# A change to a kernel

A Trainium2 kernel in raw Bass. Each change is traced through the code before it is run; then its result is given, and at the end why.

## The inputs

From the reference program:

~~~python
kernel_name = 'mk_conv_preact_d2_conv_nchw512_r4_e65bf3'
~~~

The reference program's inputs, by name, type and shape:

~~~text
x: float32 [32, 128, 56, 56]
L0_conv_w_offset: float32 [3, 1, 3]
L0_conv_w_deform: float32 [1, 1, 3]
L0_conv_b_deform: float32 [1]
L1_conv_k1_w: float32 [64, 128]
L1_conv_k1_b: float32 [64]
L1_conv_k1_g: float32 [64]
L1_conv_k1_be: float32 [64]
L1_conv_k1_m: float32 [64]
L1_conv_k1_v: float32 [64]
L1_conv_k2_w: float32 [64, 64]
L1_conv_k2_b: float32 [64]
L1_conv_k2_g: float32 [64]
L1_conv_k2_be: float32 [64]
L1_conv_k2_m: float32 [64]
L1_conv_k2_v: float32 [64]
L1_conv_q1_w: float32 [64, 128]
L1_conv_q1_b: float32 [64]
L1_conv_q1_g: float32 [64]
L1_conv_q1_be: float32 [64]
L1_conv_q1_m: float32 [64]
L1_conv_q1_v: float32 [64]
L1_conv_q2_w: float32 [64, 64]
L1_conv_q2_b: float32 [64]
L1_conv_q2_g: float32 [64]
L1_conv_q2_be: float32 [64]
L1_conv_q2_m: float32 [64]
L1_conv_q2_v: float32 [64]
L1_conv_v_w: float32 [64, 128]
L1_conv_v_b: float32 [64]
L1_conv_w_w: float32 [128, 64]
L1_conv_w_b: float32 [128]
~~~

## The kernel

This version passes the check below. Parts that the changes do not touch are left out, as marked.

~~~python
from contextlib import ExitStack
import concourse.bass as bass
from concourse import mybir
F32 = mybir.dt.float32
F32R = mybir.dt.float32r
I32 = mybir.dt.int32
ALU = mybir.AluOpType
ACT = mybir.ActivationFunctionType
AX = mybir.AxisListType
P = 128
NIMG = 32
ROUND = 4
ROUNDS = (NIMG - 4) // ROUND
H = W = 56
HALO = 4
HD = 64
GN = 4
EPS = 1e-5
NEG = -1e30
LN3 = 1.0986122886681098
TAPS = 3
UNITS = 7
STRIPS = 7
SIDE = 8
UPIX = SIDE * SIDE
SPIX = UNITS * UPIX
CHUNKS = 7
BLOCKS = 8
COLUMNS = 7
PROWS = H + 2 * HALO
BPIX = PROWS * SIDE
PAIRS = 4
KEYS = 4 * UPIX
TILES = 25
BATCH = 448
RAWPIX = H * W
RAWS = 4
RING = 5
EPAIRS = (TILES + 1) // 2
ESTRIPS = 4
SCALE, TRANSPOSE, CONTEXT, FINAL = 1, 3, 5, 6
G_SLOT = [-10, -6, -3, 1, 5, 8, 11]
RELU_FIRST = (0, 3)
QUERIES_LATER = (0, 2, 3, 6)
X1_SLOT = [-3, 2, 3, 9, 10, 14, 17]
V_SLOT = [-8, -7, -4, -1, 4, 7, 10]
BLOCK_SLOT = [-14, -13, -10, -9, -6, -5, 4]
CH = dict(aggr=12, p1=12, c1=13, d1=14, p3=15, c3=19, d4=20, a4=21, p4=21, d6=25,
          a6=25, d7=26, p7=26, c4=28, d9=28, p11=31, pw=32, c6=36, d13=37)
FIRST_UP = (3, 3, 2)
CH_OF = {0: dict(CH, d6=22), 1: dict(CH, c1=16, d1=16, p3=17, c3=20, d4=20, d6=29, a6=29, d7=30, p7=30, c4=31, d9=31, p11=33, pw=34)}
STATS_1 = {4: (0,), 5: (1,), 6: (2,), 8: (3,), 10: (4,), 12: (5, 6)}
STATS = {-3: (0,), 2: (1,), 4: (2,), 6: (3,), 8: (4,), 10: (5,), 11: (6,)}
LOAD = 19
STORE = 13
PIECES = 4
AWAKE = {CH["c3"]: 9, CH["c4"]: 5}
CHAIN_READS = ((2, "d1"), (4, "d4"), (13, "d9"), (15, "d13"))
N_DG, N_PG, N_CG, N_AG = 15, 32, 4, 4
def half_tile(h):
    return divmod(h, UNITS)
def last_tile(s):
    return (UNITS * s + UNITS - 1) // 2
def special(t):
    return t < TILES - 1 and half_tile(2 * t)[0] != half_tile(2 * t + 1)[0]
def beyond(h):
    s, u = half_tile(h)
    if s == STRIPS:
        return ()
    parts = ()
    if u == 0:
        parts += ((0, slice(0, 2), slice(0, HALO), slice(0, SIDE)),)
    if u == UNITS - 1:
        parts += ((1, slice(0, 2), slice(HALO, SIDE), slice(0, SIDE)),)
    if s == 0:
# ... lines 76 to 79 left out
def outside(t):
    return beyond(2 * t) + ("lower",) + beyond(2 * t + 1)
KINDS = []
for tile in range(TILES):
    if len(outside(tile)) > 1 and outside(tile) not in KINDS:
        KINDS.append(outside(tile))
class Image:
    def __init__(self, offset, register=None):
        self.offset, self.register = offset, register
    def __add__(self, n):
        return Image(self.offset + n, self.register)
    def exists(self):
        return self.register is not None or 0 <= self.offset < NIMG
    def parity(self):
        return self.offset % 2
    def index(self):
        return self.offset if self.register is None else self.register * ROUND + self.offset
class Event:
    def __init__(self, sem, per, step=1):
        self.sem, self.per, self.step = sem, per, step
        self.before, self.here = 0, 0
    def next(self, n=1):
        self.here += n
        return self.sem
    def count(self, m, k):
        return max(0, m.offset // self.step * self.per + k - self.before)
    def end_part(self, rounds):
        self.before += self.here * rounds
        self.here = 0
def g_slots(m):
    return [at - (FIRST_UP[g] if m.offset == 0 and g < len(FIRST_UP) else 0) for g, at in enumerate(G_SLOT)]
def ch(m):
    return CH_OF.get(m.offset, CH)
def lagged(n, t, lag):
    return (n, t - lag) if t >= lag else (n + -1, t - lag + TILES)
def slots(first, last, drain=0, register=None):
    for o in range(first, last + 1):
        for t in range(TILES):
            yield Image(o, register), t
    for t in range(drain):
        yield Image(last + 1, register), t
def build(nc, x, par, w1, w2, wv, wo, bo, bv, wg, out):
    with ExitStack() as ctx:
        def sb(name, shape, dt=F32):
            return ctx.enter_context(nc.sbuf_tensor(name, shape, dt))
        def sem(name):
            return ctx.enter_context(nc.semaphore(name))
        ident = sb("ident", [P, P])
# ... lines 128 to 177 left out
        eT = sb("eT", [P, ESTRIPS * UNITS * 2 * UPIX])
# ... lines 179 to 191 left out
        ps_s = [ctx.enter_context(nc.psum_tensor(f"ps_s{i}", [P, 512], F32)) for i in range(2)]
        ps_t = [ctx.enter_context(nc.psum_tensor(f"ps_t{i}", [P, 512], F32)) for i in range(2)]
        ps_o = [ctx.enter_context(nc.psum_tensor(f"ps_o{i}", [P, 512], F32)) for i in range(2)]
        ps_p = ctx.enter_context(nc.psum_tensor("ps_p", [P, 512], F32))
        ps_v = ctx.enter_context(nc.psum_tensor("ps_v", [P, 512], F32))
        def strip_of(m, s):
            return raw[:, m.offset % RAWS, :].rearrange(
                "p (r c) -> p r c", c=W)[:, :, SIDE * s:SIDE * (s + 1)]
# ... lines 200 to 209 left out
        v_w = sem("v_w")
        t_w = sem("t_w")
        t_vo = sem("t_vo")
        v_tab = sem("v_tab")
        a_hats = sem("a_hats")
        g_keep = sem("g_keep")
        N_ID = 2
        N_IOTA = N_ID + 1 + 4
        N_BAND = N_IOTA + 3 + 4
        events = []
        def event(name, per, step=1):
            events.append(Event(sem(name), per, step))
            return events[-1]
        x_in = [event("x_in0", 16, 2), event("x_in1", 16, 2)]
        stored = [event("stored0", 16, 2), event("stored1", 16, 2)]
        s_done = event("s_done", TILES)
        z_done = event("z_done", TILES)
        e_done = event("e_done", TILES)
        rz_done = event("rz_done", TILES)
        n_done = event("n_done", TILES)
        t_done = event("t_done", TILES)
        eT_done = event("eT_done", EPAIRS)
        c_done = event("c_done", TILES)
        o_done = event("o_done", STRIPS)
        h_ps = event("h_ps", STRIPS)
        h_done = event("h_done", STRIPS)
        qk_ps = event("qk_ps", STRIPS)
        q_done = event("q_done", STRIPS)
        k_done = event("k_done", STRIPS)
        k_copied = [event("k_copied0", 16 * 10), event("k_copied1", 16 * 3)]
        v_ps = event("v_ps", COLUMNS)
        v_done = event("v_done", COLUMNS)
        v_copied = event("v_copied", 16 * 10)
        xb_done = event("xb_done", COLUMNS)
        x1_done = event("x1_done", STRIPS)
        bs_done = event("bs_done", UNITS)
        dg, pg, cg, ag = event("dg", N_DG), event("pg", N_PG), event("cg", N_CG), event("ag", N_AG)
        K_COPIES = [1, 1, 3, 1, 3, 1, 3]
        def copies(g):
            return 16 * sum(K_COPIES[i] for i in range(g % 2, g + 1, 2))
        def items_at(n, t):
            for m, rel in ((n, t), (n + 1, t - TILES)):
                if m.exists():
                    yield m, rel
        def chain_at(n, t):
            for m, rel in ((n + 1, t + TILES), (n + 2, t), (n + 3, t - TILES)):
                if m.exists():
                    yield m, rel
        D, SQ, VE, R, T0, ROOT, POS, ZS, EX, RG, SQ1, VE1, R1, BM, M1G = (
            0, 1, 2, 3, 4, 5, 6, 9, 10, 12, 15, 16, 17, 18, 20)
        MEAN, VAR, APART = 0, 1, 2
        X_A, X_B, Y_A, Y_B = 24, 28, 32, 36
        def col(c, n=1):
            return g1[:, c:c + n]
        def moment(a, c, n=1):
            return a[:, c:c + n]
        def images(first, last, drain=0, register=None):
            with nc.Block() as block:
                @block.sync
                def _(sp):
                    sp.dma_start(par_s[:], par.rearrange("p (a b) -> p a b", a=2)).then_inc(in_par, 16)
                    sp.dma_start(wg_s[:], wg.partition_broadcast(P)).then_inc(in_wg, 16)
                    def load(m):
                        sp.wait_ge(stored[m.parity()].sem, stored[m.parity()].count(m + -4, 16))
                        sp.wait_ge(x_in[m.parity()].sem, x_in[m.parity()].count(m + -2, 16))
                        if m.offset == 0:
                            for i in range(PIECES):
# ... lines 277 to 282 left out
                        sp.dma_start(raw[:, m.offset % RAWS, :],
                                     x[m.index(), :, :]).then_inc(x_in[m.parity()].next(16), 16)
                    def store(m):
                        sp.wait_ge(o_done.sem, o_done.count(m, STRIPS))
                        sp.dma_start(out[m.index(), :, :],
                                     raw[:, m.offset % RAWS, :]
                                     ).then_inc(stored[m.parity()].next(16), 16)
                    def keys(m, g):
                        copied = k_copied[g % 2]
                        sp.wait_ge(k_done.sem, k_done.count(m, g + 1))
                        sp.wait_ge(copied.sem, copied.count(m, copies(g - 2) if g >= 2 else 0))
                        blocks = slice(g, g + 1 if g < STRIPS - 1 else g + 2)
                        sp.dma_start(kk[HD:P, blocks, 0:BPIX - UPIX],
                                     kk[0:HD, blocks, UPIX:BPIX]).then_inc(copied.next(16), 16)
                        if g >= 2 and g % 2 == 0:
                            s = g - 2
                            sp.dma_start(ksp[0:HD, s // 2, :, :],
                                         kk[0:HD, s:s + 2, BPIX - 2 * UPIX:BPIX]).then_inc(copied.next(16), 16)
                            sp.dma_start(ksp[HD:P, s // 2, :, :],
                                         kk[0:HD, s + 1:s + 3, 0:2 * UPIX]).then_inc(copied.next(16), 16)
                    def values(m, s):
                        sp.wait_ge(v_done.sem, v_done.count(m, min(s + 3, COLUMNS)))
                        sp.wait_ge(v_copied.sem, v_copied.count(m, 32 * (s // 2)))
                        sp.dma_start(v[0:HD, s, :, :], v[HD:P, s - 1, :, :]).then_inc(v_copied.next(16), 16)
                        if s < STRIPS - 2:
                            sp.dma_start(v[HD:P, s, :, :], v[0:HD, s + 1, :, :]).then_inc(v_copied.next(16), 16)
                            return
                        for to in (v[HD:P, s, :, :], v[0:HD, s + 1, :, :]):
                            sp.dma_start(to[:, 0:CHUNKS:2, :], v_last[0:HD, :, :]).then_inc(v_copied.next(16), 16)
                            sp.dma_start(to[:, 1:CHUNKS:2, :], v_last[HD:P, 0:CHUNKS // 2, :]
                                         ).then_inc(v_copied.next(16), 16)
                        sp.dma_start(v[HD:P, s + 1, :, :], v[0:HD, 0, :, :]).then_inc(v_copied.next(16), 16)
                    def slot(n, t):
                        if t == (LOAD if n.offset != -1 else 0) and (n + 3).exists():
                            load(n + 3)
                        for m, rel in items_at(n, t):
                            for g, at in enumerate(g_slots(m)):
                                if rel == at + 2:
                                    keys(m, g)
                            for s in (1, 3, 5):
                                if rel == V_SLOT[min(s + 2, COLUMNS - 1)] + 1:
                                    values(m, s)
                        if t == (STORE if n.exists() else FINAL) and (n + -1).exists():
                            store(n + -1)
                    for n, t in slots(first, last, drain, register):
                        slot(n, t)
                    for transfers in x_in + stored + k_copied + [v_copied]:
                        sp.wait_ge(transfers.sem, transfers.here)
                @block.tensor
                def _(pe):
                    def scores(n, t):
                        s, u = half_tile(2 * t)
                        if special(t):
                            pe.wait_ge(k_copied[0].sem, k_copied[0].count(n, copies(s + 2)))
                            pe.wait_ge(q_done.sem, q_done.count(n, s + 2))
                            window = ksp[:, s // 2, :, :]
                        else:
                            if u < 2:
                                g = min(s + 1, STRIPS - 1)
                                pe.wait_ge(k_copied[g % 2].sem, k_copied[g % 2].count(n, copies(g)))
                                pe.wait_ge(k_copied[(g - 1) % 2].sem, k_copied[(g - 1) % 2].count(n, copies(g - 1)))
                                pe.wait_ge(q_done.sem, q_done.count(n, s + 1))
                            window = kk[:, s:s + 2, UPIX * u:UPIX * (u + 2)]
                        i = (TILES * n.parity() + t) % 2
                        pe.wait_ge(z_done.sem, z_done.count(n, t - 1))
                        nc.tensor.matmul(ps_s[i][:, 0:KEYS].rearrange("p (s h k) -> p h s k", s=2, h=2), qq[:, t, :],
                                         window.rearrange("p h (s k) -> p h s k", s=2),
                                         start=True, stop=True).then_inc(s_done.next(), 1)
                    def transposed(n, t):
                        j = t // 2
                        o = ps_t[(EPAIRS * n.parity() + j) % 2]
                        pe.wait_ge(n_done.sem, n_done.count(n, t + 1))
                        if t % 2 == 0:
                            pe.wait_ge(eT_done.sem, eT_done.count(n, j - 1))
                        base = KEYS * (t % 2)
                        for i in range(2):
                            last = nc.tensor.transpose(
                                o[:, base:base + KEYS].rearrange("p (a s k) -> p s a k", a=2, s=2)[:, i],
                                e[:, t % RING, P * i:P * (i + 1)], ident[:])
                        last.then_inc(t_done.next(), 1)
                    def context(n, t):
                        pe.wait_ge(eT_done.sem, eT_done.count(n, t // 2 + 1))
                        for h in (2 * t, 2 * t + 1):
                            s, u = half_tile(h)
                            if s == STRIPS:
                                continue
                            if u == 0:
                                continue
                            if u == 1:
                                pe.wait_ge(o_done.sem, o_done.count(n, s - 1))
                                if s in (0, 2, 4):
                                    pe.wait_ge(v_done.sem, v_done.count(n, s + 2))
                                else:
                                    pe.wait_ge(v_copied.sem, v_copied.count(n, {1: 32, 3: 64, 5: 160, 6: 160}[s]))
                            o = ps_o[(STRIPS * n.parity() + s) % 2]
                            base = 2 * UNITS * (s % ESTRIPS)
                            last = nc.tensor.matmul(o[:, UPIX * (u - 1):UPIX * (u + 1)], v[:, s, u, :],
                                                    eT[:, UPIX * (base + 2 * u - 1):UPIX * (base + 2 * u + 1)],
                                                    start=(u == 1), stop=False, skip_group_check=True)
                            if u == UNITS - 1:
                                rim = eT[:, UPIX * base:UPIX * (base + 2 * UNITS)].rearrange("p (n k) -> p n k", k=UPIX)
                                last = nc.tensor.matmul(
                                    o[:, 0:SPIX].rearrange("p (n k) -> p n k", k=UPIX)[:, 0:UNITS:UNITS - 1, :],
                                    v[:, s, 0, :], rim[:, 0:2 * UNITS:2 * UNITS - 1, :], start=False, stop=True,
                                    skip_group_check=True)
                        last.then_inc(c_done.next(), 1)
                    def hidden(m, g):
                        if g == 0:
                            pe.wait_ge(pg.sem, pg.count(m, 32))
                        pe.wait_ge(q_done.sem, q_done.count(m, g))
                        pe.wait_ge(k_done.sem, k_done.count(m, g))
                        nc.tensor.matmul(ps_p[:, 0:SPIX].rearrange("p (r c) -> p r c", c=SIDE), w1x[:, m.parity(), :],
                                         strip_of(m, g), start=True, stop=True).then_inc(h_ps.next(), 1)
                    def query_and_key(m, g):
                        pe.wait_ge(h_done.sem, h_done.count(m, g + 1))
                        nc.tensor.matmul(ps_p[:, 0:SPIX], w2T[:], hid[:], start=True,
                                         stop=True).then_inc(qk_ps.next(), 1)
                    def values(m, b):
                        i = b // 2
                        pe.wait_ge(v_done.sem, v_done.count(m, b))
                        pe.wait_ge(xb_done.sem, xb_done.count(m, min(2 * i + 2, COLUMNS)))
                        held = [k for k, at in CHAIN_READS if ch(m + 2)[at] <= V_SLOT[b]]
                        if held and (m + 2).exists():
                            pe.wait_ge(dg.sem, dg.count(m + 2, max(held)))
                        if (m + 1).exists():
# ... lines 408 to 411 left out
                        for j in range(4 if b % 2 == 0 else CHUNKS - 4):
                            pixels = xb[:, i, 4 * (b % 2) + j, :, :].rearrange("p h k -> p (h k)")
                            last = nc.tensor.matmul(ps_v[:, P * j:P * (j + 1)], pixels,
                                                    wvoT[:], start=True, stop=True)
                        last.then_inc(v_ps.next(), 1)
                    def chain(m, at):
                        if at in (ch(m)["c1"], ch(m)["c3"], ch(m)["c4"], ch(m)["c6"]):
# ... lines 419 to 430 left out
                        if at == ch(m)["c3"]:
                            pe.wait_ge(pg.sem, pg.count(m, 8))
                            nc.tensor.matmul(ps_v[:, 8:8 + P], ones[:], diag[:], start=True, stop=True).then_inc(cg.next(), 1)
                        if at == ch(m)["c4"]:
                            pe.wait_ge(pg.sem, pg.count(m, 21))
# ... lines 436 to 441 left out
                    def tables(t):
                        if t == CH["c1"] + 1:
                            pe.wait_ge(g_const, N_ID)
                            pe.wait_ge(v_w, 3)
                            nc.tensor.transpose(ps_p[:, 0:P], w1_s[:], ident[:])
                            nc.tensor.transpose(ps_p[:, P:2 * P], w2_s[:], ident[:])
                            nc.tensor.transpose(ps_p[:, 2 * P:3 * P], wo_s[:], ident[:]).then_inc(t_w, 1)
                        if t == CH["c1"] + 3:
                            pe.wait_ge(v_tab, 3)
                            pe.wait_ge(dg.sem, dg.count(Image(0), 2))
                            nc.tensor.matmul(ps_v[:, 0:P], wv_s[0:HD, :], woT[0:HD, :], start=True, stop=True)
                            nc.tensor.matmul(ps_v[:, P:2 * P], bv_row[0:HD, :], woT[0:HD, :], start=True,
                                             stop=True).then_inc(t_vo, 1)
                        if t == CH["c3"]:
                            pe.wait_ge(v_tab, 5)
                    def awake(count):
                        for _ in range(count):
                            nc.tensor.matmul(ps_s[0][:, 0:TAPS * P], ident[:], band[:].rearrange("p a b -> p (a b)"),
                                             start=True, stop=True)
                    def slot(n, t):
                        if n.offset == first + 1:
                            tables(t)
                        if n.exists():
                            scores(n, t)
                        m, k = lagged(n, t, TRANSPOSE)
                        if m.exists():
                            transposed(m, k)
                        for m, rel in items_at(n, t):
                            for g, at in enumerate(g_slots(m)):
                                if rel == at:
                                    hidden(m, g)
                            if rel in V_SLOT:
                                values(m, V_SLOT.index(rel))
                        m, k = lagged(n, t, CONTEXT)
                        if m.exists():
                            context(m, k)
                        for m, rel in items_at(n, t):
                            for g, at in enumerate(g_slots(m)):
                                if rel == at + 1:
                                    query_and_key(m, g)
                        for m, at in chain_at(n, t):
                            chain(m, at)
                            if m.offset == 0 and at in AWAKE:
                                awake(AWAKE[at])
                    for n, t in slots(first, last, drain, register):
                        slot(n, t)
                @block.scalar
                def _(act):
                    act.wait_ge(v_zero, 2)
                    for s, d in ((w1_s[:], w1), (w2_s[0:HD, 0:HD], w2[0:HD, :]), (w2_s[HD:P, HD:P], w2[HD:P, :]),
                                 (wo_s[:], wo), (bv_s[:], bv), (wv_s[:], wv), (bo_s[:], bo)):
                        act.dma_start(s, d).then_inc(in_w, 16)
                    for to in (qq[:].rearrange("p a b -> p (a b)"), kk[:].rearrange("p a b -> p (a b)"),
                               xb[:, PAIRS - 1, CHUNKS // 2, 1, :]):
                        nc.scalar.activation(to, zero[:].to_broadcast([P, to.shape[1]]),
                                             ACT.Copy).then_inc(a_zero, 1)
                    act.wait_ge(g_zs, 1)
                    act.wait_ge(a_zero, 2)
                    def exponentials(n, t):
                        i = t % RING
                        act.wait_ge(z_done.sem, z_done.count(n, t + 1))
                        act.wait_ge(rz_done.sem, rz_done.count(n, t + 1 - RING))
                        nc.scalar.activation(e[:, i, :], e[:, i, :], ACT.Exp, bias=zmin[:, i:i + 1], scale=-1.0,
                                             accum_out=zs[:, i:i + 1]).then_inc(e_done.next(), 1)
                    def copy(n, j):
                        last = min(2 * j + 1, TILES - 1)
                        act.wait_ge(t_done.sem, t_done.count(n, last + 1))
                        h = 4 * j
                        s = half_tile(h)[0]
                        if s >= ESTRIPS:
                            act.wait_ge(c_done.sem, c_done.count(n, 2 * j + 2 - ESTRIPS * UNITS // 2))
                        else:
                            act.wait_ge(c_done.sem, c_done.count(n + -1, min(TILES, 2 * j + 2 + ESTRIPS * UNITS // 2)))
                        base = 2 * UPIX * (h % (ESTRIPS * UNITS))
                        size = 4 * 2 * UPIX if last == 2 * j + 1 else 2 * UPIX
                        nc.scalar.activation(eT[:, base:base + size], ps_t[(EPAIRS * n.parity() + j) % 2][:, 0:size],
                                             ACT.Copy).then_inc(eT_done.next(), 1)
                    def hidden(m, g):
                        act.wait_ge(h_ps.sem, h_ps.count(m, g + 1))
                        if g == 0:
                            act.wait_ge(dg.sem, dg.count(m, 15))
                        act.wait_ge(qk_ps.sem, qk_ps.count(m, g))
                        nc.scalar.activation(hid[:], ps_p[:, 0:SPIX], ACT.Relu,
                                             bias=b1x[:, m.parity():m.parity() + 1]).then_inc(h_done.next(), 1)
                    def queries(m, g):
                        act.wait_ge(qk_ps.sem, qk_ps.count(m, g + 1))
                        act.wait_ge(s_done.sem, s_done.count(m + -1, last_tile(g) + 1))
                        src = ps_p[0:HD, 0:SPIX].rearrange("p (u k) -> p u k", k=UPIX)
                        first = UNITS * g // 2
                        for b in range(2):
                            units = range((b + g) % 2, UNITS, 2)
                            at = (UNITS * g + units[0]) // 2
                            last = nc.scalar.activation(
                                qq[HD * b:HD * (b + 1), at:at + len(units), UPIX * b:UPIX * (b + 1)],
                                src[:, units[0]:UNITS:2, :], ACT.Relu, bias=bn_t[0:HD, 1:2])
                        last.then_inc(q_done.next(), 1)
                    def keys(m, g):
                        act.wait_ge(qk_ps.sem, qk_ps.count(m, g + 1))
                        act.wait_ge(s_done.sem, s_done.count(m + -1, last_tile(min(g + 1, STRIPS - 1)) + 1))
                        a = kk[0:HD, g, HALO * SIDE + HALO:HALO * SIDE + HALO + 1]
                        to = bass.AP(a.tensor, a.offset, [list(a.ap[0]), [BPIX - HALO, 2], [SIDE, H], [1, HALO]])
                        src = ps_p[HD:P, 0:SPIX].rearrange("p (r h c) -> p h r c", h=2, c=HALO)
                        nc.scalar.activation(to, src, ACT.Relu, bias=bn_t[HD:P, 1:2]).then_inc(k_done.next(), 1)
                    def slot(n, t):
                        m, k = lagged(n, t, TRANSPOSE)
                        if m.exists() and (k % 2 == 1 or k == TILES - 1):
                            copy(m, k // 2)
                        for m, rel in items_at(n, t):
                            for g in RELU_FIRST:
                                if rel == g_slots(m)[g]:
                                    hidden(m, g)
                        if n.exists():
                            exponentials(n, t)
                        for m, rel in items_at(n, t):
                            for g, at in enumerate(g_slots(m)):
                                if rel == at and g not in RELU_FIRST:
                                    hidden(m, g)
                                if rel == at + 1:
                                    keys(m, g)
                                if rel == at + (2 if g in QUERIES_LATER else 1):
                                    queries(m, g)
                        for m, at in chain_at(n, t):
                            if at == ch(m)["a4"]:
                                act.wait_ge(dg.sem, dg.count(m, 9))
                                act.wait_ge(pg.sem, pg.count((m + -1), 15))
                                for k in range(TAPS):
                                    nc.scalar.activation(hats[:, k, 0, :], iota_f[:], ACT.Abs, bias=col(POS + k),
                                                         scale=-1.0).then_inc(ag.next(), 1)
                                for k in range(TAPS) if m.offset == 0 else ():
                                    act.wait_ge(ag.sem, ag.count(m, k + 1))
                                    nc.scalar.activation(hats[:, k, 1, :], hats[:, k, 0, :], ACT.Relu, bias=ones[:, 0:1],
                                                         scale=-1.0).then_inc(a_hats, 1)
                            if at == ch(m)["a6"]:
                                act.wait_ge(dg.sem, dg.count(m, 10))
                                nc.scalar.activation(col(EX), col(ZS), ACT.Exp, bias=nbd[:, 0:1],
                                                     scale=-1.0).then_inc(ag.next(), 1)
                    for n, t in slots(first, last, drain, register):
                        slot(n, t)
                @block.gpsimd
                def _(gp):
                    n = [0]
                    def done(instruction):
                        n[0] += 1
                        instruction.then_inc(g_const, 1)
                        gp.wait_ge(g_const, n[0])
                    done(gp.memset(ident[:], 0.0))
                    done(gp.affine_select(out=ident[:], in_=ident[:], compare_op=ALU.not_equal, fill=1.0,
                                          base=0, pattern=[[-1, P]], channel_multiplier=1))
                    done(gp.memset(ones[:], 1.0))
                    gp.wait_ge(in_par, 16)
# ... lines 592 to 611 left out
                    def borders():
                        gp.wait_ge(v_zero, 3)
                        cut = 0
                        for k, kind in enumerate(KINDS):
                            parts = slice(0, HD)
                            for part in kind:
                                if part == "lower":
                                    parts = slice(HD, P)
                                    continue
                                s_at, h_at, rs, cs = part
                                gp.memset(keep[parts, k, :].rearrange("p (s h r c) -> p s h r c", s=2, h=2, c=SIDE)[
                                    :, s_at, h_at, rs, cs], 0.0).then_inc(g_keep, 1)
                                cut += 1
                                gp.wait_ge(g_keep, cut)
                        gp.wait_ge(a_zero, 3)
                    def chain(m, at):
                        def steps(first, *instructions):
                            for i, make in enumerate(instructions):
                                gp.wait_ge(pg.sem, pg.count(m, first + i))
                                make().then_inc(pg.next(), 1)
                        def rsqrt(to, ve, t):
                            return (lambda: gp.tensor_tensor(to, ve, mhalf[:, 0:1], ALU.pow),
                                    lambda: gp.tensor_scalar(t, to, to, ve, ALU.mult, ALU.mult),
                                    lambda: gp.tensor_scalar(t, t, -0.5, 1.5, ALU.mult, ALU.add),
                                    lambda: gp.tensor_tensor(to, to, t, ALU.mult))
                        def variance(to, square, of):
                            return lambda: gp.tensor_scalar(to, square, moment(of, VAR), EPS, ALU.add, ALU.add)
# ... lines 639 to 655 left out
                            def tap(k):
                                far, hat = hats[:, k, 0, :], hats[:, k, 1, :]
                                return (lambda: gp.tensor_scalar(hat, far, -1.0, 1.0, ALU.mult, ALU.add),
                                        lambda: gp.tensor_scalar(hat, hat, 0.0, wg_s[:, 9 + k:10 + k], ALU.max, ALU.mult))
# ... lines 660 to 689 left out
                    def shifted(m, s):
                        gp.wait_ge(h_ps.sem, h_ps.count(m, s + 1))
                        gp.wait_ge(xb_done.sem, xb_done.count(m, min(s + 2, COLUMNS)))
                        to = strip_of(m, s)
                        gp.tensor_scalar(to, to, col(X_A + m.offset % RAWS), col(X_B + m.parity()), ALU.mult,
                                         ALU.add).then_inc(x1_done.next(), 1)
                    def spread(m, b):
                        i, half = divmod(b, 2)
                        if b == 0:
                            gp.wait_ge(pg.sem, pg.count(m, 31))
                            gp.wait_ge(x_in[m.parity()].sem, x_in[m.parity()].count(m, 16))
                            if m.offset == 0:
                                for piece in x_piece:
                                    gp.wait_ge(piece, 16)
                        gp.wait_ge(v_ps.sem, v_ps.count(m + -1, min(2 * i + 2, COLUMNS)))
                        rows = raw[:, m.offset % RAWS, :].rearrange("p (r c) -> p r c", c=W)
                        if b == COLUMNS - 1:
                            to = xb[:, i, :, :, :].rearrange("p n h k -> p (n h) k")[:, 0:CHUNKS, :]
                        else:
                            to = xb[:, i, :, half, :]
                        to = to.rearrange("p n (r c) -> p n r c", c=SIDE)
                        if b == 0:
                            parts = ((slice(0, HALO), slice(W - HALO, W)), (slice(HALO, SIDE), slice(0, HALO)))
                        else:
                            parts = ((slice(0, SIDE), slice(SIDE * b - HALO, SIDE * b + HALO)),)
                        for cs, at in parts:
                            for k, rs, src in ((0, slice(0, HALO), rows[:, H - HALO:H, at]),
                                               (0, slice(HALO, SIDE), rows[:, 0:HALO, at]),
                                               (slice(1, CHUNKS), slice(0, SIDE), rows[:, HALO:H - HALO, at].rearrange(
                                                   "p (n r) c -> p n r c", r=SIDE))):
                                last = gp.tensor_scalar(to[:, k, rs, cs], src, col(Y_A + m.parity()),
                                                        col(Y_B + m.parity()), ALU.mult, ALU.add)
                        last.then_inc(xb_done.next(), 1)
                    def slot(n, t):
                        for m, at in chain_at(n, t):
                            chain(m, at)
                        if n.offset == first + 1 and t == CH["p3"] + 1:
                            borders()
                        for m, rel in items_at(n, t):
                            for b in range(COLUMNS):
                                if rel == BLOCK_SLOT[b]:
                                    spread(m, b)
                            if rel in X1_SLOT:
                                shifted(m, X1_SLOT.index(rel))
                    for n, t in slots(first, last, drain, register):
                        slot(n, t)
                @block.vector
                def _(dve):
                    nc.vector.memset(w2_s[:], 0.0).then_inc(v_zero, 1)
                    nc.vector.memset(zero[:], 0.0).then_inc(v_zero, 1)
                    nc.vector.memset(keep[:], 1.0).then_inc(v_zero, 1)
                    dve.wait_ge(g_const, N_ID)
                    made_so_far = [0]
                    def bn(instruction):
                        made_so_far[0] += 1
                        instruction.then_inc(v_bn, 1)
                        dve.wait_ge(v_bn, made_so_far[0])
                    dve.wait_ge(in_par, 16)
                    dve.wait_ge(g_bn, 3)
                    bn(nc.vector.tensor_tensor(bn_w[:, 2, :], bn_w[:, 1, :], bn_w[:, 1, :], ALU.mult))
                    bn(nc.vector.tensor_tensor(bn_w[:, 2, :], bn_w[:, 2, :], bn_w[:, 0, :], ALU.mult))
                    bn(nc.vector.tensor_scalar(bn_w[:, 2, :], bn_w[:, 2, :], -0.5, 1.5, ALU.mult, ALU.add))
# ... lines 752 to 756 left out
                    dve.wait_ge(in_wg, 16)
                    bn(nc.vector.tensor_reduce(spread_s[:], ident[:].rearrange("p (a b) -> p b a", b=GN), AX.X, ALU.add))
                    bn(nc.vector.tensor_scalar(spread_s[:], spread_s[:], 2.0, 2.0 / GN, ALU.mult, ALU.subtract))
                    bn(nc.vector.tensor_scalar(nbd[:], wg_s[:, 12:13], -1.0, None, ALU.mult))
                    mask_steps = [0]
                    def made(instruction):
                        mask_steps[0] += 1
                        instruction.then_inc(v_mask, 1)
                        dve.wait_ge(v_mask, mask_steps[0])
# ... lines 766 to 787 left out
                    def crosses():
                        outer = [P, 2, SIDE, SIDE]
                        def cross(k, a, op):
                            for i in range(2):
                                rows = a[:, 0, SIDE * i:SIDE * (i + 1)].unsqueeze(1).unsqueeze(3).to_broadcast(outer)
                                columns = a[:, 1, :].rearrange("p (h c) -> p h c", h=2).unsqueeze(2).to_broadcast(outer)
                                to = cells[:, k, P * i:P * (i + 1)].rearrange("p (h r c) -> p h r c", h=2, r=SIDE)
                                nc.vector.tensor_tensor(to, rows, columns, op).then_inc(v_mask, 1)
                                mask_steps[0] += 1
                        cross(0, within, ALU.mult)
                        cross(1, square, ALU.is_equal)
                        cross(2, none, ALU.max)
                        cross(3, none, ALU.mult)
                    def mask_table():
                        dve.wait_ge(v_mask, mask_steps[0])
                        made(nc.vector.tensor_tensor(cells[:, 1, :], cells[:, 1, :], cells[:, 2, :], ALU.max))
                        made(nc.vector.tensor_tensor(cells[:, 0, :], cells[:, 0, :], cells[:, 1, :], ALU.mult))
                        made(nc.vector.tensor_scalar(cells[:, 0, :], cells[:, 0, :], -NEG, NEG, ALU.mult, ALU.add))
                        made(nc.vector.scalar_tensor_tensor(mask[:].rearrange("p a b c d -> p (a b c d)"),
                                                            cells[:, 3, :], LN3, cells[:, 0, :], ALU.mult, ALU.add))
                    def tables(t):
                        if t == CH["d4"] + 1:
                            distances()
                        if t == CH["c1"]:
                            dve.wait_ge(in_w, 7 * 16)
                            dve.wait_ge(g_const, N_ID + 1)
                            nc.vector.tensor_scalar(w1_s[:], w1_s[:], bn_s[:, 0:1], None, ALU.mult).then_inc(v_w, 1)
                            nc.vector.tensor_scalar(w2_s[:], w2_s[:], bn_s[:, 1:2], None, ALU.mult).then_inc(v_w, 1)
                            nc.vector.tensor_scalar(bv_row[:], ones[:], bv_s[:, 0:1], None, ALU.mult).then_inc(v_w, 1)
                        if t == CH["d1"] + 1:
                            dve.wait_ge(t_w, 1)
                            nc.vector.tensor_copy(w1T[:], ps_p[:, 0:P]).then_inc(v_tab, 1)
                            nc.vector.tensor_copy(w2T[:], ps_p[:, P:2 * P]).then_inc(v_tab, 1)
                            nc.vector.tensor_copy(woT[:], ps_p[:, 2 * P:3 * P]).then_inc(v_tab, 1)
                        if t == CH["c1"] + 4:
                            dve.wait_ge(g_const, N_BAND)
                            for k in range(TAPS):
                                nc.vector.tensor_scalar(conv[:, k, :], band[:, TAPS - 1, :], wg_s[:, 3 * k:3 * k + 1], None,
                                                        ALU.mult).then_inc(v_w, 1)
                            for j in (1, 2):
                                dve.wait_ge(v_w, 3 + 3 * j)
                                for k in range(TAPS):
                                    nc.vector.scalar_tensor_tensor(conv[:, k, :], band[:, TAPS - 1 - j, :],
                                                                   wg_s[:, 3 * k + j:3 * k + j + 1], conv[:, k, :],
                                                                   ALU.mult, ALU.add).then_inc(v_w, 1)
                            dve.wait_ge(v_w, 12)
                            dve.wait_ge(t_vo, 1)
                            nc.vector.tensor_copy(wvoT[:], ps_v[:, 0:P]).then_inc(v_tab, 1)
                            nc.vector.tensor_copy(wobv[:], ps_v[:, P:2 * P]).then_inc(v_tab, 1)
                            dve.wait_ge(v_tab, 5)
                    def masked(n, t):
                        i = t % RING
                        dve.wait_ge(s_done.sem, s_done.count(n, t + 1))
                        dve.wait_ge(t_done.sem, t_done.count(n, t + 1 - RING))
                        dve.wait_ge(e_done.sem, e_done.count(n, t + 1 - RING))
                        nc.vector.tensor_tensor_reduce(
                            e[:, i, :], ps_s[(TILES * n.parity() + t) % 2][:, 0:KEYS],
                            mask[:].rearrange("p s h a b -> p (s h a b)"), scale=-1.0, scalar=3e38,
                            op0=ALU.add, op1=ALU.min, accum_out=zmin[:, i:i + 1]).then_inc(z_done.next(), 1)
                    def reciprocals(n, t):
                        i = t % RING
                        dve.wait_ge(e_done.sem, e_done.count(n, t + 1))
                        nc.vector.reciprocal(rz[:, i:i + 1], zs[:, i:i + 1]).then_inc(rz_done.next(), 1)
                    def scaled(n, t):
                        i = t % RING
                        dve.wait_ge(rz_done.sem, rz_done.count(n, t + 1))
                        if outside(t) not in KINDS:
                            nc.vector.tensor_scalar(e[:, i, :], e[:, i, :], rz[:, i:i + 1], None,
                                                    ALU.mult).then_inc(n_done.next(), 1)
                        else:
                            nc.vector.scalar_tensor_tensor(e[:, i, :], e[:, i, :], rz[:, i:i + 1],
                                                           keep[:, KINDS.index(outside(t)), :],
                                                           ALU.mult, ALU.mult).then_inc(n_done.next(), 1)
                    def final(n, s):
                        dve.wait_ge(c_done.sem, c_done.count(n, last_tile(s) + 1))
                        dve.wait_ge(x1_done.sem, x1_done.count(n, s + 1))
                        to = strip_of(n, s)
                        nc.vector.tensor_tensor(
                            to, to, ps_o[(STRIPS * n.parity() + s) % 2][:, 0:SPIX].rearrange("p (r c) -> p r c", c=SIDE),
                            ALU.add).then_inc(o_done.next(), 1)
                    def values(m, b):
                        i = b // 2
                        dve.wait_ge(v_ps.sem, v_ps.count(m, b + 1))
                        if b == 0:
                            dve.wait_ge(v_copied.sem, v_copied.count(m + -1, 160))
                        if b % 2 == 0:
                            dve.wait_ge(c_done.sem, c_done.count(m + -1, last_tile(min(2 * i + 1, STRIPS - 1)) + 1))
                        first, last = 4 * (b % 2), min(CHUNKS, 4 * (b % 2) + 4)
                        to = v[:, 2 * i, first:last, :] if b < COLUMNS - 1 else v_last[:]
                        nc.vector.tensor_tensor(to, ps_v[:, 0:P * (last - first)].rearrange("p (a b) -> p a b", b=P),
                                                wobv[:].unsqueeze(1).to_broadcast([P, last - first, P]),
                                                ALU.add).then_inc(v_done.next(), 1)
                    def chain(m, at):
                        def step(k, instruction):
                            instruction.then_inc(dg.next(), 1)
                            dve.wait_ge(dg.sem, dg.count(m, k))
                        for u in (STATS_1 if m.offset == 1 else STATS).get(at, ()):
                            if u == (2 * (PIECES - 1) if m.offset == 0 else 0):
                                dve.wait_ge(x_in[m.parity()].sem, x_in[m.parity()].count(m, 16))
                            if u == 0:
                                dve.wait_ge(dg.sem, dg.count(m + -1, 1))
# ... lines 889 to 893 left out
                        if at == ch(m)["aggr"]:
                            dve.wait_ge(bs_done.sem, bs_done.count(m, UNITS))
                            dve.wait_ge(dg.sem, dg.count(m, 0))
                            step(1, nc.vector.bn_aggr(moment(of_x, MEAN, 2), stats[:].rearrange("p a b -> p (a b)")))
# ... lines 898 to 903 left out
                        if at == ch(m)["d4"]:
# ... lines 905 to 911 left out
                            step(8, nc.vector.tensor_tensor(col(POS, 3), col(POS, 3), base_f[:], ALU.add))
                            step(9, nc.vector.tensor_scalar(col(POS, 3), col(POS, 3), 0.0, P - 1.0, ALU.max, ALU.min))
                        if at == ch(m)["p4"] and m.offset == 0:
                            dve.wait_ge(pg.sem, pg.count(m, 9))
                            dve.wait_ge(a_hats, 1)
                            nc.vector.tensor_scalar(hat_sum[:], hats[:, 0, 1, :], wg_s[:, 9:10], None,
                                                    ALU.mult).then_inc(pg.sem, 1)
                            for k in range(1, TAPS):
                                dve.wait_ge(a_hats, k + 1)
                                dve.wait_ge(pg.sem, pg.count(m, 9 + k))
                                nc.vector.scalar_tensor_tensor(hat_sum[:], hats[:, k, 1, :], wg_s[:, 9 + k:10 + k],
                                                               hat_sum[:], ALU.mult, ALU.add
                                                               ).then_inc(pg.sem, 1 if k < TAPS - 1 else 6)
                        if at == ch(m)["d6"]:
                            dve.wait_ge(pg.sem, pg.count(m, 17))
                            step(10, nc.vector.scalar_tensor_tensor(junk[:], pooled_row[:], 1.0, hat_sum[:],
                                                                   ALU.mult, ALU.mult, accum_out=col(ZS)))
                        if at == ch(m)["d7"]:
                            dve.wait_ge(ag.sem, ag.count(m, 4))
                            dve.wait_ge(pg.sem, pg.count(m, 9))
                            step(11, nc.vector.scalar_tensor_tensor(col(EX), col(EX), 1.0, col(ROOT), ALU.add, ALU.mult))
                            step(12, nc.vector.reciprocal(col(RG), col(EX)))
                        if at == ch(m)["d9"]:
                            dve.wait_ge(cg.sem, cg.count(m, 3))
                            step(13, nc.vector.tensor_copy(in_x1[:], ps_v[:, 0:2 + GN]))
                            step(14, nc.vector.scalar_tensor_tensor(squares[:], moment(in_x1, APART, GN), 1.0,
                                                                    moment(in_x1, APART, GN), ALU.mult, ALU.mult,
                                                                    accum_out=col(SQ1)))
                        if at == ch(m)["d13"]:
                            dve.wait_ge(cg.sem, cg.count(m, 4))
                            dve.wait_ge(h_done.sem, h_done.count(m + -2, STRIPS))
                            step(15, nc.vector.tensor_tensor(b1x[:, m.parity():m.parity() + 1], ps_v[:, 0:1],
                                                             bn_t[:, 0:1], ALU.add))
                    def slot(n, t):
                        if n.offset == first + 1:
                            tables(t)
                        if n.offset == -1 and t == CH["d7"] - TILES + 1:
                            crosses()
                        if n.offset == -1 and t == CH["d13"] - TILES + 2:
                            mask_table()
                        if n.exists():
                            masked(n, t)
                        m, k = lagged(n, t, SCALE)
                        if m.exists():
                            reciprocals(m, k)
                            scaled(m, k)
                        for m, at in chain_at(n, t):
                            chain(m, at)
                        m, k = lagged(n, t, FINAL)
                        if m.exists():
                            for s in range(STRIPS):
                                if k == last_tile(s):
                                    final(m, s)
                        for m, rel in items_at(n, t):
                            if rel in V_SLOT:
                                values(m, V_SLOT.index(rel))
                    for n, t in slots(first, last, drain, register):
                        slot(n, t)
        images(-3, NIMG - 1, drain=FINAL + 1)
def kernel(**inputs):
# ... lines 972 to 977 left out
    def stacked(top, bottom, layer):
        return _np.stack([_np.concatenate([a[f"{top}{layer}_{p}"], a[f"{bottom}{layer}_{p}"]])
                          for p in ("b", "g", "be", "m", "v")], axis=1)
# ... lines 981 to 993 left out
    args = [nc.dram_tensor(k, t.shape, _mybir.dt.from_np(t.dtype), kind="ExternalInput").ap()
            for k, t in arrays.items()]
    args.append(nc.dram_tensor("out_0_dram", (NIMG, P, H * W), _mybir.dt.float32, kind="ExternalOutput").ap())
# ... lines 997 to 1000 left out
~~~

## The check

Each version is built for the chip and then run in the instruction-level simulator with its race detector on. The run must end, and the outputs must be finite and agree with the reference within bounds. A version can fail by a data race, a semaphore race, a deadlock, NaN or inf, wrong values, a read of memory that it has not written, or a refusal by the build. The simulator fills memory that was never written with NaN and refuses most reads of bytes that still belong to an earlier tile. The race detector takes semaphore waits and drains, with what follows from them, as order. Queue order serves between TensorE's matmuls and transposes, except in the row-tile case below; on another engine it does not order a compute instruction's write after an earlier compute instruction's read, whatever the distance. It also counts as data races, when nothing orders them, two engines on one PSUM bank and 32-partition quadrant, reads included; two matmuls from different row tiles of one tiling mode into one bank and quadrant; and two Pool instructions in which different Q7 cores both read or both write the same 16 partitions, the cores being counted from each operand's start partition. A wait on an engine's compute instruction covers its earlier compute instructions. Most reads of SBUF or PSUM bytes last written under another tensor's name are refused, padding included.

## Change 1, to the kernel above

~~~diff
--- before.py
+++ after.py
@@ -46,7 +46,7 @@
 V_SLOT = [-8, -7, -4, -1, 4, 7, 10]
 BLOCK_SLOT = [-14, -13, -10, -9, -6, -5, 4]
 CH = dict(aggr=12, p1=12, c1=13, d1=14, p3=15, c3=19, d4=20, a4=21, p4=21, d6=25,
-          a6=25, d7=26, p7=26, c4=28, d9=28, p11=31, pw=32, c6=36, d13=37)
+          a6=25, d7=26, p7=26, c4=28, d9=28, p11=31, pw=32, c6=38, d13=38)
 FIRST_UP = (3, 3, 2)
 CH_OF = {0: dict(CH, d6=22), 1: dict(CH, c1=16, d1=16, p3=17, c3=20, d4=20, d6=29, a6=29, d7=30, p7=30, c4=31, d9=31, p11=33, pw=34)}
 STATS_1 = {4: (0,), 5: (1,), 6: (2,), 8: (3,), 10: (4,), 12: (5, 6)}
@@ -947,7 +947,7 @@
                             tables(t)
                         if n.offset == -1 and t == CH["d7"] - TILES + 1:
                             crosses()
-                        if n.offset == -1 and t == CH["d13"] - TILES + 2:
+                        if n.offset == -1 and t == CH["d13"] - TILES + 1:
                             mask_table()
                         if n.exists():
                             masked(n, t)
~~~

### Trace

1. The diff, in order.
- Hunk 1: in `CH`, `c6` goes from 36 to 38 and `d13` from 37 to 38. Both entries of `CH_OF` copy `CH`, so every image takes the new values. Touched: `ps_v`, `b1x`, and the semaphores `cg` and `dg`.
- Hunk 2: the slot that calls `mask_table()` changes from `CH["d13"] - TILES + 2` to `CH["d13"] - TILES + 1`. Touched: `cells`, `mask`, `v_mask`.

2. Hunk 2 by numbers. Before: 37 - 25 + 2 = 14. After: 38 - 25 + 1 = 14. `mask_table()` still runs at n = -1, t = 14, after `crosses()` at t = 26 - 25 + 1 = 2. Nothing moves here.

3. Where do the new positions fall? `chain_at(n, t)` yields, in order, (n+1, t+25), (n+2, t), (n+3, t-25). For image 0, at = 38 means n = -1, t = 13. Before the change, `c6` was at (-1, 11) and `d13` at (-1, 12). For image m in general, at = 38 is slot (m-1, 13).

4. Does `c6` still miss the value matmuls in `ps_v`? `V_SLOT` ends at 10, so `values(m-1)` finishes at slot (m-1, 10). `values(m, 0)` has rel = -8, which is slot (m-1, 17). Slot 13 lies between them, so the position does not cross a value matmul. The `(m + 1).exists()` waits are left out, but this placement does not depend on them.

5. Does the order of `dg` on the Vector queue still hold? Each `step(k, ...)` adds one and then waits for `dg.count(m, k)`, which is 15m + k with `before` = 0. Image 0 makes 1 to 14 up to `d9` at 28, and 15 at `d13`. Image 1 starts with `aggr` = 12, since `CH_OF[1]` does not override it. `aggr` for image 1 comes at n + 2 = 1, so n = -1, t = 12.

6. The Vector program at slot (-1, 12) first gets (0, 37), then (1, 12). In the old version (0, 37) was `d13`, so `step(15, ...)` raised `dg` to 15, and image 1's `aggr` followed in the same slot. Now (0, 37) matches nothing. The program goes to (1, 12), where `dve.wait_ge(dg.sem, dg.count(m, 0))` waits for 15*1 + 0 = 15.

7. Could anything else bring `dg` to 15 there? `dg.next()` is used in the Vector engine's `step`. Image 0 has numbered steps through 14 by then, `d9` ending in `step(14, ...)`. The missing one is `step(15, ...)`, at (-1, 13) on the same queue, behind the wait. Parts of `chain` are left out, but the printed numbers 1, 8 to 15 and `N_DG` = 15 fix one increment per step. The statistics part increments `bs_done`, whose total is `UNITS`. So `dg` stands at 14 and the wait for 15 is never met: the Vector queue blocks on its own later instruction.

8. The same holds for a middle image: at (m-1, 12), image m+1's `aggr` waits for 15(m+1), while image m's fifteenth step is at (m-1, 13). Only the last image, 31, has no successor `aggr` to block it. The first meeting is already at image 1.

9. Is there a second cycle, between engines? For image 0, `g_slots` gives -10 - 3 = -13, so `hidden(0, 0)` is at (-1, 12) and `query_and_key(0, 0)` at (-1, 13). On the Tensor queue, `query_and_key` precedes the `chain_at` loop in that slot. It waits `h_done.count(0, 1)` = 1. ScalarE makes that only after `dg.count(0, 15)` = 15. `d13` makes 15 after `cg.count(0, 4)` = 4, and `c6`, the last of the four PE positions for `N_CG` = 4, now sits behind `query_and_key` on the Tensor queue. That is PE to ScalarE to VectorE to PE, closed. The body of `c6` is left out, yet its position among the four `cg` steps is clear. For later images `query_and_key` is at slot 16, so this cycle belongs to image 0 alone.

10. Does a race come before the block? In the moved region `b1x` for image 0 has no reader until `dg` reaches 15, and `c6` is not reached if PE stops first. The printed lines show no earlier unordered access.

11. Weighing: the step 6 wait is certain on every schedule, since one queue waits on its own later increment. Step 9 independently blocks the first image too. Hunk 2 is neutral. The forecast is a deadlock at slot (-1, 12), before any output is stored.

Verdict before the run: it deadlocks (chance of passing: 2 in 100).

### Result

The version deadlocked.

~~~text
DeadlockException: Deadlock detected!
simulate(): machine quiescent with 10 timeline(s) still parked — deadlock:
  Core 0: DVE waits for an instruction of its own.
  Core 0: DVE is stuck at I-23434 (BNStatsAggregate, kernel.py:897): dg (Sem145) is 14 and must be >= 15. DVE I-23434 (BNStatsAggregate, kernel.py:897) would add 1, but DVE is stuck at it; 465 more instructions would add to it.
  Core 0: PE is stuck at I-1643 (Matmult, kernel.py:398): h_done (Sem133) is 0 and must be >= 1. ACT I-13043 (Activation, kernel.py:524) would add 1, but comes 1 instruction after I-13042, where ACT is stuck; 223 more instructions would add to it.
  Core 0: SP is stuck at I-68 (EventSemaphore, just before kernel.py:295): k_done (Sem136) is 0 and must be >= 1. ACT I-13046 (Activation, kernel.py:544) would add 1, but comes 3 instructions after I-13042, where ACT is stuck; 223 more instructions would add to it.
  Core 0: PL is stuck at I-19330 (EventSemaphore, just before kernel.py:643): dg (Sem145) is 14 and must be >= 16. DVE I-23434 (BNStatsAggregate, kernel.py:897) would add 1, but DVE is stuck at it; 465 more instructions would add to it.
  Core 0: ACT is stuck at I-13042 (EventSemaphore, just before kernel.py:524): dg (Sem145) is 14 and must be >= 15. DVE I-23434 (BNStatsAggregate, kernel.py:897) would add 1, but DVE is stuck at it; 465 more instructions would add to it.
~~~

## Trying a fix

Steps 6 and 7 found it: `BNStatsAggregate` waits for `dg` 15 at 14, while `step(15, ...)` lies behind it on DVE; PL's 16 follows. Step 9 explains PE at `h_done` 0 and ACT at `dg` 15. `d13` must return to 37, and `c6` must precede `query_and_key`: 37 at latest.

~~~diff
--- before.py
+++ after.py
@@ -47,5 +47,5 @@
 BLOCK_SLOT = [-14, -13, -10, -9, -6, -5, 4]
 CH = dict(aggr=12, p1=12, c1=13, d1=14, p3=15, c3=19, d4=20, a4=21, p4=21, d6=25,
-          a6=25, d7=26, p7=26, c4=28, d9=28, p11=31, pw=32, c6=38, d13=38)
+          a6=25, d7=26, p7=26, c4=28, d9=28, p11=31, pw=32, c6=37, d13=37)
 FIRST_UP = (3, 3, 2)
 CH_OF = {0: dict(CH, d6=22), 1: dict(CH, c1=16, d1=16, p3=17, c3=20, d4=20, d6=29, a6=29, d7=30, p7=30, c4=31, d9=31, p11=33, pw=34)}
~~~

At slot (-1, 12) `chain_at` yields (0, 37) before (1, 12), so step 15 precedes `aggr`. On the Tensor queue `c6` follows `hidden(0, 0)` but precedes `query_and_key`, and stays clear of value matmuls. `mask_table()` moves from slot 14 to 13, yet the Vector engine has no work between those places, so its program is unchanged. The left-out waits of `c6` are the small remaining risk. Chance of passing: 94 in 100.

The patched version passed the check.

The run confirms that 37 for both entries passes the simulator's check; the patched version was not run on a chip. The patch cures the fault and adds no wait. It gives up the one-slot delay of `d13` and one of the two slots of `c6`. No run tested `c6=38` with `d13=37`, so the bound that `c6` be at 37 at latest rests on step 9. That no Vector work lies between the two places of `mask_table()` draws partly on left-out chain lines.

## Why change 1 failed

The deciding rule comes from the code and the message: an in-order queue cannot pass a wait that only its own later instruction meets. Before the change, the order of `chain_at` protected these lines: in slot (-1, 12) it yields (0, 37), which was `d13`, ahead of (1, 12), image 1's `aggr`. A chip would hang as well; the Trainium skill's page "Debugging Trainium Hangs" lists unsatisfiable semaphore waits as a usual cause.

The trace in hindsight. Steps 5 to 7 decided it, and they hold. Step 7 drew on left-out chain lines for one increment per numbered step and for `bs_done`; the reported total settles the first. Step 9 relied on the unprinted `c6` body, and no run isolates its second cycle. The patched version lacks it: `c6` at (-1, 12) precedes `query_and_key(0, 0)` at (-1, 13). Step 2's slot 14 holds for the change, while the patched version calls `mask_table()` at 13.

To carry over. When a pipelined chain step is moved to a later slot, list what the next image's chain does on the same queue in the slots crossed, and compare its cumulative semaphore wait with the increments issued before it.
